# A change to a kernel

A Trainium2 kernel in raw Bass. Each change is traced through the code before it is run; then its result is given, and at the end why.

## The inputs

The reference program's inputs, by name, type and shape:

~~~text
L0_attn_x: float32 [2, 1024, 128]
L0_attn_wq: float32 [128, 128]
L0_attn_bq: float32 [128]
L0_attn_wk: float32 [128, 128]
L0_attn_bk: float32 [128]
L0_attn_wv: float32 [128, 128]
L0_attn_bv: float32 [128]
L0_attn_wo: float32 [128, 128]
L0_attn_bo: float32 [128]
L0_ffn_w1_w: float32 [512, 128]
L0_ffn_w1_s: float32 [512]
L0_ffn_w2_w: float32 [512, 128]
L0_ffn_w2_s: float32 [512]
L0_ffn_h1_w: float32 [512, 512]
L0_ffn_h1_s: float32 [512]
L0_ffn_h2_w: float32 [512, 512]
L0_ffn_h2_s: float32 [512]
L0_ffn_w3_w: float32 [128, 512]
L0_ffn_w3_s: float32 [128]
~~~

## The kernel

This version passes the check below. Parts that the changes do not touch are left out, as marked.

~~~python
from contextlib import ExitStack
import concourse.bass as bass
from concourse import mybir
ALU = mybir.AluOpType
# ... lines 5 to 10 stand in the diff
H, DH = 16, 8
HID = 512
TOK = B * L
SCALE = 1.0 / H ** 0.5
EPS = 1e-5
C = 512
NC_ = TOK // C
HG = 4
# ... lines 19 to 29 stand in the diff
TSTEP = 5
# ... lines 31 to 39 stand in the diff
MAX_BANK, PV_BANK, T_BANK = 2, 6, 7
JOB_BANKS = [0, 1, 6, 7]
WO_BANK, X1T_BANK, INEXACT_BANK = [2, 3, 6, 7], [5, 4, 6, 7], 4
GATE_BANK, GELU_BANK, W3_BANK = 0, 4, 0
SLICE = {"w1": 0, "w2": 1, "h1": 2, "h2": 2 + MT, "w3": 2 + 2 * MT}
SLICES = 3 + 2 * MT
WINDOWS = (2, 3, 4, 2)
FLAGGED = 8
ORDER = [("gate", 0), ("gate", 1), ("h1", 0), ("h1", 1), ("gate", 2), ("gate", 3)]
ORDER += [("h1", c) for c in (2, 3)] + [("h2", c) for c in range(NC_)]
RING = 4
MOVES = [(0, 0, 8), (1, 0, 6), (1, 6, 7), (1, 7, 8)]
# ... lines 52 to 58 stand in the diff
        def sb(name, shape, dt=F32):
# ... lines 60 to 65 stand in the diff
        wo_sb = wq_sb
        w_sb = sb("w_sb", [P, SLICES, HID])
        w_first = sb("w_first", [P, SLICES, HID], BF16)
        w_more = w_sb[:, :, :].rearrange("p n c -> p (n c)").bitcast(BF16)\
            .rearrange("p (n a c) -> p n a c", a=2, c=HID)
        w_left = sb("w_left", [P, HID])
        bq_sb, bk_sb = sb("bq_sb", [P, 1]), sb("bk_sb", [P, 1])
# ... lines 73 to 89 stand in the diff
        attn_c = xT_sb
        den_c = [sb(f"den_c{n}", [P, (u1 - u0) * C * HG // P]) for n, (_, u0, u1) in enumerate(MOVES)]
        v_sb = sb("v_sb", [P, G_ALL, KT, HG * DH])
        v_pad = sb("v_pad", [P, 2, KT, HG, 32])
# ... lines 94 to 101 stand in the diff
            .rearrange("p (n c) -> p n c", c=HID)
        ones = sb("ones", [P, 1], BF16)
        inexact = sb("inexact", [1, 1], mybir.dt.int32)
        z = sb("z", [P, 2, TILES, D])
        xr = z[:, :, :, :].rearrange("p s t d -> p s (t d)")
        any_more = sb("any_more", [1, 1])
        warmed = sb("warmed", [P, 1])
        stats, mv = sb("stats", [P, TILES, 6]), sb("mv", [P, 2, TILES, 2])
        veps, rstd, power = sb("veps", [P, 2, TILES]), sb("rstd", [P, 2, TILES]), sb("power", [P, TILES])
        ps = ctx.enter_context(nc.psum_tensor("ps", [P, 8, C], F32))
        ps_t = ps[:, T_BANK, :].bitcast(BF16)[:, 0:P]
        in_x = [sem(f"in_x{c}") for c in range(NC_)]
        in_k, in_q, in_v = sem("in_k"), sem("in_q"), sem("in_v")
        in_bk, in_bq = sem("in_bk"), sem("in_bq")
# ... lines 116 to 131 stand in the diff
        rows_in = [[sem(f"rows_in{s}{c}") for c in range(QC)] for s in range(2)]
        v_staged = sem("v_staged")
        max_scores = sem("max_scores")
        max_taken = sem("max_taken")
        msplit_step = sem("msplit_step")
        max_split = sem("max_split")
        max_turned = sem("max_turned")
        max_copied = sem("max_copied")
        mrow_in = [sem(f"mrow_in{s}") for s in range(2)]
# ... lines 141 to 181 left out
        def _(sp):
            xT_c = xT.rearrange("p (c t) -> c p t", c=NC_)
            sp.dma_start(xT_sb[:, 0:C], xT_c[0]).then_inc(in_x[0], 16)
            sp.dma_start(bk_sb[:], bk).then_inc(in_bk, 16)
            sp.dma_start(xT_sb[:, C:2 * C], xT_c[1]).then_inc(in_x[1], 16)
            sp.dma_start(bq_sb[:], bq).then_inc(in_bq, 16)
            sp.dma_start(wv_sb[:], wvT).then_inc(in_v, 16)
# ... lines 189 to 211 stand in the diff
                load_q(g, slot, 1)
# ... lines 213 to 251 stand in the diff
                sp.wait_ge(q_out[c], STORE_INC)
            for dst, src in ((w_sb[:, SLICE["w1"], :], w1T), (w_sb[:, SLICE["w2"], :], w2T),
                             (w_sb[:, SLICE["h1"]:SLICE["h1"] + MT, :], h1T.rearrange("(k p) o -> p k o", p=P)),
                             (w_sb[:, SLICE["h2"]:SLICE["h2"] + MT, :], h2T.rearrange("(k p) o -> p k o", p=P)),
                             (w_sb[:, SLICE["w3"], :].rearrange("p (k o) -> p k o", k=MT),
                              w3T.rearrange("(k p) o -> p k o", p=P))):
                sp.dma_start(dst, src).then_inc(in_w, 16)
            with sp.Fori(0, ITERS - 1) as i:
                load_max(i, 1)
                load_max(i, 2)
                sp.wait_ge(scores, i * (STEPS * HG) + STEPS * HG // 2)
# ... lines 263 to 265 left out
                sp.wait_ge(scores, i * (STEPS * HG) + STEPS * HG)
# ... lines 267 to 270 left out
            for dst, src in ((s3_bc[:], w3s.partition_broadcast(P)),
                             (s_sb["w1s"][:], w1s), (s_sb["w2s"][:], w2s),
                             (s_sb["h1s"][:], h1s), (s_sb["h2s"][:], h2s)):
                sp.dma_start(dst, src).then_inc(in_ffn, 16)
            def gather(n):
                b, u0, u1 = MOVES[n]
                sp.wait_ge(unit_out, b * 8 + u1)
                for j in range(HG):
                    row = attn[32 * j + DH:32 * j + DH + 1, b * 8 + u0:b * 8 + u1, :]
# ... lines 280 to 282 left out
            def spread(n):
                b, u0, u1 = MOVES[n]
                sp.wait_ge(den_ready, n + 1)
                g0, g1 = u0 // QC, (u1 + QC - 1) // QC
                t0, t1 = (0, L) if u1 - u0 >= QC else (u0 % QC * C, u0 % QC * C + C)
# ... lines 288 to 290 left out
                for g in range(g0, g1):
                    sp.dma_start(den[g * HG * DH:(g + 1) * HG * DH, b * L + t0:b * L + t1],
                                 dram[:, g - g0].unsqueeze(1).broadcast_to([HG, DH, t1 - t0]))\
                      .then_inc(den_back[n], 16)
            def move(n):
                b, u0, u1 = MOVES[n]
                sp.wait_ge(unit_out, b * 8 + u1)
                for g in range(u0 // QC, (u1 + QC - 1) // QC):
                    q0, q1 = max(u0, g * QC), min(u1, g * QC + QC)
                    for j in range(HG):
                        sp.dma_start(attn_c[(g * HG + j) * DH:(g * HG + j + 1) * DH,
                                            b * L + (q0 - g * QC) * C:b * L + (q1 - g * QC) * C],
                                     attn[32 * j:32 * j + DH, b * 8 + q0:b * 8 + q1, :]
# ... lines 304 to 320 left out
            def store(n, c, t0, t1):
                sp.wait_ge(out_ready, n + 1)
                at = bass.ds(c * TILES + t0, t1 - t0)
                sp.dma_start(out_t[:, at, :], xres[:, at, :]).then_inc(out_in, 16)
            with sp.Fori(0, NC_ - 1) as c:
                store(c, c, 0, TILES)
            for n, (c, t0, t1) in enumerate(PIECES):
# ... lines 328 to 330 left out
        def _(act):
            act.dma_start(wk_sb[:], wkT).then_inc(in_k, 16)
            act.dma_start(wq_sb[:], wqT).then_inc(in_q, 16)
            def warm(func):
                nc.scalar.activation(warmed[:], zeros[:, 0:1], func)
            act.wait_ge(zeros_set, 1)
            warm(ACT.Exp)
            act.wait_ge(in_bk, 16)
            for n, (name, c) in enumerate(JOBS):
# ... lines 340 to 350 stand in the diff
                    nc.scalar.activation(probs[:, k % 2, h, :], ps[:, ST_BANK[h], :], ACT.Exp,
                                         scale=SCALE).then_inc(exp_done, 1)
            attn_flat = arena[1][:, 0:2 * U_ALL * C].bitcast(F32)
            def copy_max(i, w):
                act.wait_ge(max_turned, i * PER + w + 1)
                nc.scalar.activation(mT[:, w % 2, :], ps_t, ACT.Copy).then_inc(max_copied, 1)
            def units(i, last):
                for k in range(STEPS):
                    if not (last and k == STEPS - 1):
                        exps(i, k + 1, (0, 1, 2))
                    if k % KT == KT - 1:
                        act.wait_ge(pv_done, i * STEPS + k + 1)
                        nc.scalar.activation(attn_flat[:, bass.ds(i * (PER * C) + k // KT * C, C)],
                                             ps[:, PV_BANK, :], ACT.Copy).then_inc(unit_out, 1)
                    if not (last and k == STEPS - 1):
                        exps(i, k + 1, (3,))
                    if k % KT == TSTEP and not (last and k // KT == PER - 1):
# ... lines 368 to 373 left out
            def first(order, name, c, m):
                at = order * MT + m
                act.wait_ge(tile_mm, at + 1)
                if name == "gate":
                    if c > 0 or m >= 2:
                        act.wait_ge(gated, c * MT + m - 1)
                    nc.scalar.activation(gate[:, m % 2, :], ps[:, GATE_BANK + 2 * (m % 2), :], ACT.Silu,
                                         scale=s_sb["w1s"][:, m:m + 1]).then_inc(tile_act, 1)
                else:
                    act.wait_ge(hid_ready, at - RING + 1)
                    nc.scalar.activation(hf[:, m % RING, :], ps[:, GELU_BANK + m % 2, :], ACT.Gelu,
                                         scale=s_sb[name + "s"][:, m:m + 1]).then_inc(tile_act, 1)
            def second(order, name, c, m):
# ... lines 387 to 390 left out
                nc.scalar.activation(hid[name == "h1"][:, 0, m, bass.ds(c * C, C)], hf[:, m % RING, :],
                                     ACT.Copy).then_inc(part1, 1)
            def third(order, name, c, m):
                act.wait_ge(left1, order * MT + m + 1)
                nc.scalar.activation(hid[name == "h1"][:, 1, m, bass.ds(c * C, C)], hf[:, m % RING, :],
                                     ACT.Copy).then_inc(part2, 1)
            def steps(tiles, arena_from=None):
# ... lines 398 to 412 left out
            steps([(order, name, c, m) for order, (name, c) in enumerate(ORDER[0:6]) for m in range(MT)],
                  ORDER.index(("h1", 0)) * MT)
            warm(ACT.Gelu)
            with act.Fori(2, NC_) as c:
                steps([(c + 4, "h1", c, m) for m in range(MT)])
            with act.Fori(0, NC_ - 1) as c:
                steps([(c + 8, "h2", c, m) for m in range(MT)])
            last = (len(ORDER) - 1, "h2", NC_ - 1)
            for m in range(MT):
                first(*last, m)
                second(*last, m)
                if m > 0:
                    third(*last, m - 1)
        @block.gpsimd
        def _(pool):
# ... lines 428 to 454 stand in the diff
            pool.wait_ge(ones_set, 4)
            def stage_v(g, slot):
                nc.gpsimd.tensor_copy(
                    v_pad[:, slot, :, :, 0:DH],
# ... lines 459 to 484 stand in the diff
                nc.gpsimd.tensor_tensor(first, w, none, ALU.add).then_inc(w_step, 1)
                pool.wait_ge(w_step, n * 4 + 1)
                nc.gpsimd.tensor_tensor(w_left[:], w, first, ALU.subtract).then_inc(w_step, 1)
                pool.wait_ge(w_step, n * 4 + 2)
                nc.gpsimd.tensor_tensor(second, w_left[:], none, ALU.add).then_inc(w_step, 1)
                pool.wait_ge(w_step, n * 4 + 3)
                nc.gpsimd.tensor_tensor(third, w_left[:], second, ALU.subtract).then_inc(w_step, 1)
# ... lines 492 to 501 left out
            def rstds(n, slot, k):
                pool.wait_ge(var_ready, n + 1)
                nc.gpsimd.tensor_scalar(veps[:, slot, 0:k], mv[:, slot, 0:k, 1], EPS, None, ALU.add)\
                  .then_inc(pow_step, 1)
                pool.wait_ge(pow_step, n + 1)
                nc.gpsimd.tensor_tensor(rstd[:, slot, 0:k], veps[:, slot, 0:k], power[:, 0:k], ALU.pow)\
                  .then_inc(rstd_ready, 1)
            def third_x1(c):
                pool.wait_ge(x1_split, 3 * c + 3)
                nc.gpsimd.tensor_tensor(x1T[:, 2, c * C:(c + 1) * C], xr[:, c % 2, :],
                                        x1T[:, 1, c * C:(c + 1) * C], ALU.subtract).then_inc(x1T_ready, 1)
            def thirds(order, name, c, tiles=MT):
                dst = hid[name == "h1"]
                for m in range(tiles):
                    pool.wait_ge(part2, order * MT + m + 1)
                    nc.gpsimd.tensor_tensor(dst[:, 2, m, bass.ds(c * C, C)], hf[:, m % RING, :],
                                            dst[:, 1, m, bass.ds(c * C, C)], ALU.subtract)\
                      .then_inc(hid_ready, 1)
            pool.wait_ge(in_w, 80)
            for w in range(PER):
                if w > 0:
                    split_max(ITERS - 1, w)
                if w == 1:
                    pool.wait_ge(in_mid, 48)
                    nc.gpsimd.tensor_tensor(xres[:], xres[:],
                                            bo_bc[:, :].unsqueeze(1).broadcast_to([P, TOK // P, D]),
                                            ALU.add).then_inc(xres_ready, 1)
# ... lines 529 to 544 left out
            with pool.Fori(2, NC_) as c:
                thirds(c + 4, "h1", c)
            thirds(8, "h2", 0)
            for c in range(1, NC_):
                thirds(c + 8, "h2", c, MT if c < NC_ - 1 else MT - 1)
                rstds(c + (NC_ - 1), (c - 1) % 2, TILES)
            for n, (c, t0, t1) in enumerate(PIECES):
# ... lines 552 to 571 stand in the diff
                dve.wait_ge(v_proj, c + 1)
                b, k0 = c // (NC_ // B), (c % (NC_ // B)) * TILES
                nc.vector.tensor_tensor(
                    v_sb[:, b * NG:(b + 1) * NG, k0:k0 + TILES, :],
                    ps[:, MAX_BANK + c, :].rearrange("p (t g e) -> p g t e", t=TILES, g=NG),
# ... lines 577 to 588 stand in the diff
                turn(0, t)
            with dve.Fori(0, ITERS - 1) as i:
                for k in range(STEPS):
                    turn(i, TURNS + LEAD + 2 * k)
                    turn(i, TURNS + LEAD + 2 * k + 1)
            def invert(n):
                dve.wait_ge(den_in[n], 64)
                nc.vector.reciprocal(den_c[n][:], den_c[n][:]).then_inc(den_ready, 1)
            def norm(c):
                if c == 0:
                    dve.wait_ge(den_back[0], 16 * NG)
                    dve.wait_ge(moved[0], MOVED[0])
                if c == QC:
                    dve.wait_ge(den_back[1], 16 * (NG - 1))
                    dve.wait_ge(moved[1], MOVED[1])
                if c >= QC:
                    dve.wait_ge(den_back[c], 16)
                    dve.wait_ge(moved[c], MOVED[c])
                at = slice(c * C, (c + 1) * C)
                nc.vector.tensor_tensor(attn_c[:, at], attn_c[:, at], den[:, at], ALU.mult)\
# ... lines 609 to 613 left out
            def statistics(n, slot, psum, add, scaled=False):
                tiles = add.shape[1]
                zc = z[:, slot, 0:tiles]
                psum = psum.rearrange("p (t d) -> p t d", t=tiles)
                if scaled:
                    nc.vector.tensor_tensor(zc, psum, s3_bc[:, :].unsqueeze(1).broadcast_to([P, tiles, D]),
                                            ALU.mult).then_inc(z_step, 1)
                    dve.wait_ge(z_step, n - (NC_ - 1))
                nc.vector.tensor_tensor(zc, zc if scaled else psum, add, ALU.add).then_inc(z_ready, 1)
# ... lines 623 to 627 left out
                for t in range(tiles):
                    ins = nc.vector.bn_aggr(mv[:, slot, t, :], stats[:, t, :])
                ins.then_inc(var_ready, 1)
            def normalize(n, slot, dst):
                dve.wait_ge(rstd_ready, n + 1)
                for t in range(dst.shape[1]):
                    ins = nc.vector.tensor_scalar(dst[:, t, :], z[:, slot, t, :], mv[:, slot, t, 0:1],
                                                  rstd[:, slot, t:t + 1], ALU.subtract, ALU.mult)
                return ins
            def first_stats(c):
# ... lines 638 to 642 left out
                statistics(c, c % 2, ps[:, WO_BANK[c], :], xres[:, c * TILES:(c + 1) * TILES, :])
            def first_apply(c):
                if c == 0:
                    dve.wait_ge(v_staged, G_ALL)
                normalize(c, c % 2, x1[:, c * TILES:(c + 1) * TILES, :]).then_inc(x1_ready, 1)
            def split_x1(c):
                at = slice(c * C, (c + 1) * C)
                bank = ps[:, X1T_BANK[c], :]
                dve.wait_ge(x1_turned, c + 1)
                nc.vector.tensor_copy(x1T[:, 0, at], bank).then_inc(x1_split, 1)
                dve.wait_ge(x1_split, 3 * c + 1)
                nc.vector.tensor_tensor(xr[:, c % 2, :], bank, x1T[:, 0, at], ALU.subtract)\
                  .then_inc(x1_split, 1)
                dve.wait_ge(x1_split, 3 * c + 2)
                nc.vector.tensor_copy(x1T[:, 1, at], xr[:, c % 2, :]).then_inc(x1_split, 1)
            def gate_tile(order, c, m):
                at = order * MT + m
                dve.wait_ge(tile_act, at + 1)
                if order > 0:
                    dve.wait_ge(hid_ready, at - RING + 1)
                nc.vector.scalar_tensor_tensor(
                    out=hf[:, m % RING, :], in0=ps[:, GATE_BANK + 2 * (m % 2) + 1, :],
                    scalar=s_sb["w2s"][:, m:m + 1], in1=gate[:, m % 2, :],
                    op0=ALU.mult, op1=ALU.mult).then_inc(gated, 1)
            def leave(order, name, c, m):
                dve.wait_ge(part1, order * MT + m + 1)
                nc.vector.tensor_tensor(hf[:, m % RING, :], hf[:, m % RING, :],
                                        hid[name == "h1"][:, 0, m, bass.ds(c * C, C)], ALU.subtract)\
                  .then_inc(left1, 1)
            def steps(chunks, between={}):
# ... lines 673 to 682 left out
            for k in range(STEPS):
                for t in (TURNS + LEAD + 2 * k, TURNS + LEAD + 2 * k + 1):
                    if t < PER * TURNS:
# ... lines 686 to 698 left out
            nc.vector.tensor_reduce(any_more[:], ps[0:1, INEXACT_BANK, :], AX.X, ALU.max)\
# ... lines 700 to 707 left out
            steps([(0, "gate", 0), (1, "gate", 1)], {MT: lambda: invert(3), MT + 2: lambda: norm(2)})
            norm(3)
            steps([(2, "h1", 0)],
# ... lines 711 to 713 left out
            steps([(3, "h1", 1), (4, "gate", 2), (5, "gate", 3)])
            with dve.Fori(2, NC_) as c:
                steps([(c + 4, "h1", c)])
            pieces = [(c, 0, TILES, W3_BANK + (c + 1) % 2, c % 2) for c in range(NC_ - 1)]
            pieces += [(c, t0, t1, W3_BANK + 2 + n, 1 - n) for n, (c, t0, t1) in enumerate(PIECES)]
            def last_stats(n):
                c, t0, t1, bank, slot = pieces[n]
                dve.wait_ge(w3_done, n + 1)
                statistics(n + NC_, slot, ps[:, bank, 0:(t1 - t0) * P],
                           x1[:, c * TILES + t0:c * TILES + t1, :], True)
            def last_apply(n):
                c, t0, t1, bank, slot = pieces[n]
                normalize(n + NC_, slot, xres[:, c * TILES + t0:c * TILES + t1, :]).then_inc(out_ready, 1)
            steps([(8, "h2", 0)])
            for c in (1, 2):
                steps([(c + 8, "h2", c)])
                last_stats(c - 1)
                last_apply(c - 1)
            steps([(11, "h2", 3)])
            at = slice((NC_ - 1) * C, NC_ * C)
            dve.wait_ge(left1, len(ORDER) * MT)
            nc.vector.tensor_copy(hid[0][:, 1, MT - 1, at], hf[:, (MT - 1) % RING, :]).then_inc(last_step, 1)
            dve.wait_ge(last_step, 1)
            nc.vector.tensor_tensor(hid[0][:, 2, MT - 1, at], hf[:, (MT - 1) % RING, :],
                                    hid[0][:, 1, MT - 1, at], ALU.subtract).then_inc(last_ready, 1)
# ... lines 739 to 744 left out
            last_apply(4)
        @block.tensor
        def _(pe):
            for n, (name, c) in enumerate(JOBS):
                pe.wait_ge(in_x[c], 16)
                if n == 0:
                    pe.wait_ge(in_k, 16)
# ... lines 752 to 758 stand in the diff
                    pe.wait_ge(in_v, 32)
                    for c in range(NC_):
                        pe.wait_ge(in_x[c], 16)
                        for t in range(TILES):
                            ins = nc.tensor.matmul(ps[:, MAX_BANK + c, t * P:(t + 1) * P],
                                                   xT_sb[:, c * C + t * P:c * C + (t + 1) * P], wv_sb[:],
# ... lines 765 to 771 stand in the diff
                    if t % TURNS == 0:
# ... lines 773 to 787 stand in the diff
                slot, qc = w // QC % 2, w % QC
                if k > 0 or h == 3:
                    pe.wait_ge(exp_done, i * (STEPS * HG) + k * HG + (1 - HG, 0, 3 - HG, 2)[h])
                if h == 2 and kt == TSTEP + 2 and not (last and w == PER - 1):
# ... lines 792 to 799 stand in the diff
                if kt == 0 and w % QC == 0:
                    pe.wait_ge(v_staged, i * (PER // QC) + w // QC + 1)
                pe.wait_ge(exp_done, i * (STEPS * HG) + k * HG + HG)
                for h in range(HG):
                    ins = nc.tensor.matmul(ps[32 * h:32 * h + 32, PV_BANK, :], v_pad[:, w // QC, kt, h, :],
                                           probs[:, k % 2, h, :], start=(kt == 0), stop=(kt == KT - 1),
                                           tile_position=(0, 32 * h))
# ... lines 807 to 816 stand in the diff
                busy(2)
                if t == TURNS + 2:
                    pe.wait_ge(ident_ready, 3)
                    turn_max(0, 0)
            busy(2)
            for h in range(HG):
                if h == 2:
# ... lines 824 to 826 left out
                score(0, 0, h)
            busy(3)
            def out_proj(c):
                pe.wait_ge(chunk_normed, c + 1)
                if c == 0:
                    pe.wait_ge(in_mid, 48)
                    pe.wait_ge(max_taken, U_ALL * TURNS)
                if c == 2:
                    pe.wait_ge(unit_out, U_ALL)
                for t in range(TILES):
                    at = slice(c * C + t * P, c * C + (t + 1) * P)
                    ins = nc.tensor.matmul(ps[:, WO_BANK[c], t * P:(t + 1) * P], attn_c[:, at], wo_sb[:],
                                           start=True, stop=True)
                ins.then_inc(wo_done, 1)
            def turn_x1(c):
# ... lines 842 to 844 left out
                for t in range(TILES):
                    ins = nc.tensor.transpose(ps[:, X1T_BANK[c], t * P:(t + 1) * P],
                                              x1[:, c * TILES + t, :], ident[:])
                ins.then_inc(x1_turned, 1)
            def count(n0, n1):
                pe.wait_ge(flagged, 1 if n0 == 0 else 2)
                for n in range(n0, n1):
                    ins = nc.tensor.matmul(ps[0:1, INEXACT_BANK, :], ones[:], nonzero[:, n - n0, :],
                                           start=(n == 0), stop=(n == SLICES - 1))
                ins.then_inc(counted, 1)
            BEHIND = {STEPS - 9: (out_proj, 0), STEPS - 8: (out_proj, 1),
                      STEPS - 7: (count, 0, FLAGGED), STEPS - 5: (count, FLAGGED, SLICES),
                      STEPS - 4: (turn_x1, 0), STEPS - 2: (turn_x1, 1)}
            def units(i, last):
                for k in range(STEPS):
# ... lines 860 to 877 stand in the diff
                    if last and k in BEHIND:
                        stage, *of = BEHIND[k]
                        stage(*of)
            with pe.Fori(0, ITERS - 1) as i:
                units(i, False)
            units(ITERS - 1, True)
            pe.wait_ge(inexact_set, 1)
            more_parts = pe.value_load(inexact[0:1, 0:1], min_val=0, max_val=1)
            def product_sums(dsts, ks, operands):
                def product(n, a, j, k, start, stop):
                    stationary, moving = operands(n, a, j, k)
                    return nc.tensor.matmul(dsts[n], stationary, moving, start=start, stop=stop)
                for n in range(len(dsts)):
                    for k in range(ks):
                        for j in range(PARTS):
                            if (k, j) != (ks - 1, PARTS - 1):
                                product(n, 0, j, k, k + j == 0, False)
                with pe.If(more_parts > 0):
                    for n in range(len(dsts)):
                        for a in range(1, PARTS):
                            for k in range(ks):
                                for j in range(PARTS):
                                    product(n, a, j, k, False, False)
                for n in range(len(dsts)):
                    ins = product(n, 0, PARTS - 1, ks - 1, False, True)
# ... lines 903 to 905 left out
            def gate_tile(c, m):
                if c > 0 or m >= 2:
                    pe.wait_ge(gated, c * MT + m - 1)
                cols, at = slice(m * P, (m + 1) * P), slice(c * C, (c + 1) * C)
                bank = GATE_BANK + 2 * (m % 2)
                product_sums([ps[:, bank, :], ps[:, bank + 1, :]], 1,
                             lambda n, a, j, k: (weight(a, SLICE[("w1", "w2")[n]], cols), x1T[:, j, at]))\
                    .then_inc(tile_mm, 1)
            def gelu_tile(order, name, c, m):
                cols, src = slice(m * P, (m + 1) * P), hid[name == "h2"]
                pe.wait_ge(tile_act, order * MT + m - 1)
                product_sums([ps[:, GELU_BANK + m % 2, :]], MT,
                             lambda n, a, j, k: (weight(a, SLICE[name] + k, cols),
                                                 src[:, j, k, bass.ds(c * C, C)]))\
# ... lines 920 to 943 left out
            def w3_products(c, bank, t0, t1):
                pe.wait_ge(hid_ready, min((c + 9) * MT, len(ORDER) * MT - 1))
                for t in range(t0, t1):
                    at = slice(c * C + t * P, c * C + (t + 1) * P)
                    ins = product_sums([ps[:, bank, (t - t0) * P:(t - t0 + 1) * P]], MT,
                                       lambda n, a, j, k: (hid[0][:, j, k, at],
                                                           weight(a, SLICE["w3"], slice(k * D, (k + 1) * D))))
# ... lines 951 to 958 left out
            for n, (c, t0, t1) in enumerate(PIECES):
                w3_products(c, W3_BANK + 2 + n, t0, t1)
def kernel(L0_attn_x, L0_attn_wq, L0_attn_bq, L0_attn_wk, L0_attn_bk, L0_attn_wv, L0_attn_bv,
# ... lines 962 to 970 left out
    x = np.ascontiguousarray(np.asarray(L0_attn_x).reshape(TOK, D))
# ... lines 972 to 975 left out
        "bq": columns(L0_attn_bq, 1), "bk": columns(L0_attn_bk, 1),
        "bv": np.ascontiguousarray(L0_attn_bv), "bo": np.ascontiguousarray(L0_attn_bo),
        "w1T": turned(L0_ffn_w1_w), "w2T": turned(L0_ffn_w2_w),
        "h1T": turned(L0_ffn_h1_w), "h2T": turned(L0_ffn_h2_w), "w3T": turned(L0_ffn_w3_w),
        "w1s": columns(L0_ffn_w1_s, MT), "w2s": columns(L0_ffn_w2_s, MT),
        "h1s": columns(L0_ffn_h1_s, MT), "h2s": columns(L0_ffn_h2_s, MT),
        "w3s": np.ascontiguousarray(L0_ffn_w3_s),
# ... lines 983 to 990 stand in the diff
    r = run_bass_kernel_spmd(nc, [{f"in_{n}": a for n, a in arrays.items()}], core_ids=[0])
    return r.results[0]["out"].reshape(B, L, D)
~~~

## The check

Each version is built for the chip and then run in the instruction-level simulator with its race detector on. The run must end, and the outputs must be finite and agree with the reference within bounds. A version can fail by a data race, a semaphore race, a deadlock, NaN or inf, wrong values, a read of memory that it has not written, or a refusal by the build. The simulator fills memory that was never written with NaN and refuses most reads of bytes that still belong to an earlier tile.

## Change 1, to the kernel above

~~~diff
--- before.py
+++ after.py
@@ -5,6 +5,7 @@
 ACT = mybir.ActivationFunctionType
 AX = mybir.AxisListType
 F32 = mybir.dt.float32
+F32R = mybir.dt.float32r
 BF16 = mybir.dt.bfloat16
 P = 128
 B, L, D = 2, 1024, 128
@@ -19,11 +20,15 @@
 NG = H // HG
 G_ALL = B * NG
 QC = L // C
+ARENA = 16512
 U_ALL = G_ALL * QC
 KT = L // P
 PARTS = 3
-ROWS = DH * PARTS * PARTS
+HALVES = 2
+ROWS = DH * HALVES * HALVES
 MROWS = ROWS + PARTS
+GROUP = 64
+PAIR = HG // 2
 QT = C // P
 TURNS = HG * QT
 LEAD = 7
@@ -31,9 +36,9 @@
 PER = 4
 STEPS = PER * KT
 ITERS = U_ALL // PER
-LOAD_INC = [16 * (PARTS + 1), 16 * PARTS]
-STORE_INC = 16 * PARTS
-MROW_INC = 16
+LOAD_INC = [16 * 6, 16 * 2]
+STORE_INC = 16 * HALVES
+MROW_INC = 32
 MT = HID // P
 TILES = C // P
 ST_BANK = [0, 1, 7, 1]
@@ -52,7 +57,8 @@
 MOVED = [16 * HG * ((u1 - u0 + QC - 1) // QC) for _, u0, u1 in MOVES]
 PIECES = [(3, 0, 2), (3, 2, 4)]
 JOBS = [("k", 0), ("k", 1), ("q", 0), ("q", 1), ("k", 2), ("k", 3), ("q", 2), ("q", 3)]
-DVE_JOBS = [0, 1, 2]
+def head_of(t):
+    return 2 * (t % 2) + t % TURNS // (2 * QT), t % TURNS // 2 % QT
 def build(nc, xT, x, wqT, wkT, wvT, woT, bq, bk, bv, bo, w1T, w2T, h1T, h2T, w3T,
           w1s, w2s, h1s, h2s, w3s, k_dram, q_dram, den_dram, out):
     with ExitStack() as ctx:
@@ -60,6 +66,7 @@
             return ctx.enter_context(nc.sbuf_tensor(name, shape, dt))
         def sem(name):
             return ctx.enter_context(nc.semaphore(name))
+        arena = [sb(f"arena{n}", [P, PARTS * MT * TOK], BF16) for n in range(2)]
         xT_sb = sb("xT_sb", [P, TOK])
         xres = sb("xres", [P, TOK // P, D])
         wq_sb, wk_sb, wv_sb = (sb(f"w{n}_sb", [P, D]) for n in "qkv")
@@ -73,17 +80,15 @@
         bv_bc, bo_bc, s3_bc = (sb(n, [P, D]) for n in ("bv_bc", "bo_bc", "s3_bc"))
         s_sb = {n: sb(f"{n}_sb", [P, MT]) for n in ("w1s", "w2s", "h1s", "h2s")}
         ident, ident_bf = sb("ident", [P, P]), sb("ident_bf", [P, P], BF16)
-        arena = [sb(f"arena{n}", [P, PARTS * MT * TOK], BF16) for n in range(2)]
         hid = [a[:, :].rearrange("p (i m t) -> p i m t", i=PARTS, m=MT) for a in arena]
-        qk = arena[0][:, 0:4 * HG * L]
-        qx = qk[:, 0:2 * HG * L].rearrange("p (s c h t) -> p s c h t", s=2, c=QC, h=HG)
-        kx = qk[:, 2 * HG * L:4 * HG * L].rearrange("p (s h t) -> p s h t", s=2, h=HG)
-        proj = arena[0][:, 4 * HG * L:].bitcast(F32).rearrange("p (n c) -> p n c", c=C)
+        qx = nc.alloc_sbuf_tensor_at("qx", [P, 2, QC, PAIR, C], F32R, offset=ARENA)
+        kx = nc.alloc_sbuf_tensor_at("kx", [P, 2, PAIR, L], F32R, offset=ARENA + 2 * QC * PAIR * C * 4)
+        low = arena[0][:, 8 * PAIR * L:].bitcast(F32).rearrange("p (n t) -> p n t", n=2)
         attn = arena[1][:, 0:2 * U_ALL * C].bitcast(F32).rearrange("p (u c) -> p u c", c=C)
         probs = arena[1][:, 2 * U_ALL * C:].bitcast(F32).rearrange("p (s h c) -> p s h c", s=2, h=HG)
         prt = sb("prt", [P, 2 * PARTS * TOK], BF16)
-        part = {n: prt[:, a * PARTS * TOK:(a + 1) * PARTS * TOK].rearrange("p (i t) -> p i t", i=PARTS)
-                for a, n in enumerate("qk")}
+        high = prt[:, 0:4 * TOK].bitcast(F32).rearrange("p (n t) -> p n t", n=2)
+        part = {n: (high[:, a], low[:, a]) for a, n in enumerate("qk")}
         den = prt[:, 0:2 * TOK].bitcast(F32)
         x1T = prt[:, 2 * TOK:5 * TOK].rearrange("p (i t) -> p i t", i=PARTS)
         gate = prt[:, 5 * TOK:6 * TOK].bitcast(F32).rearrange("p (s c) -> p s c", s=2)
@@ -94,8 +99,8 @@
         negmax = sb("negmax", [P, 2, TURNS])
         zeros = sb("zeros", [P, TURNS])
         mrest = sb("mrest", [P, TURNS])
-        mpart = sb("mpart", [P, 2, P // TURNS, TURNS], BF16)
-        mT = sb("mT", [P, 2, P], BF16)
+        mpart = sb("mpart", [P, 2, P], BF16)
+        mT = sb("mT", [P, 2, P])
         x1 = v_sb[:, :, :, :].rearrange("p g k e -> p (g k e)").rearrange("p (t d) -> p t d", d=D)
         hf = sb("hf", [P, RING, C])
         nonzero = hf[:, :, :].rearrange("p n c -> p (n c)").bitcast(BF16)\
@@ -116,16 +121,13 @@
         in_mid = sem("in_mid")
         in_ffn = sem("in_ffn")
         zeros_set = sem("zeros_set")
-        rows_set = [sem(f"rows_set{s}") for s in range(2)]
+        rows_set = sem("rows_set")
         ones_set = sem("ones_set")
         ident_ready = sem("ident_ready")
         job_done = sem("job_done")
         v_proj = sem("v_proj")
-        proj_ready = sem("proj_ready")
-        split_act = sem("split_act")
-        split_dve = sem("split_dve")
-        split_q1 = sem("split_q1")
-        split_pool = sem("split_pool")
+        split_high = sem("split_high")
+        split_low = sem("split_low")
         v_ready = sem("v_ready")
         k_out = [sem(f"k_out{b}") for b in range(B)]
         q_out = [sem(f"q_out{c}") for c in range(NC_)]
@@ -189,23 +191,26 @@
             for c in range(2, NC_):
                 sp.dma_start(xT_sb[:, c * C:(c + 1) * C], xT_c[c]).then_inc(in_x[c], 16)
             sp.dma_start(bv_bc[:], bv.partition_broadcast(P)).then_inc(in_v, 16)
-            def store_k(b, i):
-                sp.dma_start(k_dram[i, :, b * NG:(b + 1) * NG].rearrange("d g h t -> (g h) d t"),
-                             part["k"][:, i, b * L:(b + 1) * L]).then_inc(k_out[b], 16)
+            def store_k(b, j):
+                sp.dma_start(k_dram[j, :, b * NG:(b + 1) * NG].rearrange("d g h t -> (g h) d t"),
+                             part["k"][j][:, b * L:(b + 1) * L]).then_inc(k_out[b], 16)
             def store_q(c, i):
                 b, qc = c // QC, c % QC
                 sp.dma_start(q_dram[i, :, qc, b * NG:(b + 1) * NG].rearrange("d g h t -> (g h) d t"),
-                             part["q"][:, i, c * C:(c + 1) * C]).then_inc(q_out[c], 16)
+                             part["q"][i][:, c * C:(c + 1) * C]).then_inc(q_out[c], 16)
             def load_k(g, slot):
-                src = k_dram[:, :, bass.ds(g, 1)].rearrange("j d o h t -> o (j d) (h t)")
-                sp.dma_start(kx[0:ROWS, slot].rearrange("r h t -> r (h t)"),
-                             src.broadcast_to([PARTS, PARTS * DH, HG * L])).then_inc(rows_in[slot][0], 16)
+                for r in range(2):
+                    for j in range(HALVES):
+                        at = r * GROUP + j * HALVES * DH
+                        src = k_dram[j, :, bass.ds(g, 1), r * PAIR:(r + 1) * PAIR].rearrange("d o h t -> o d (h t)")
+                        sp.dma_start(kx[at:at + HALVES * DH, slot].bitcast(F32).rearrange("r h t -> r (h t)"),
+                                     src.broadcast_to([HALVES, DH, PAIR * L])).then_inc(rows_in[slot][0], 16)
             def load_q(g, slot, qc):
-                for i in range(PARTS):
-                    r = slice(DH * PARTS * i, DH * PARTS * (i + 1))
-                    src = q_dram[i, :, qc, bass.ds(g, 1)].rearrange("d o h t -> o d (h t)")
-                    sp.dma_start(qx[r, slot, qc].rearrange("r h t -> r (h t)"),
-                                 src.broadcast_to([PARTS, DH, HG * C])).then_inc(rows_in[slot][qc], 16)
+                for r in range(2):
+                    src = q_dram[:, :, qc, bass.ds(g, 1), r * PAIR:(r + 1) * PAIR]\
+                        .rearrange("i d o h t -> o (i d) (h t)")
+                    sp.dma_start(qx[r * GROUP:r * GROUP + ROWS, slot, qc].bitcast(F32).rearrange("r h t -> r (h t)"),
+                                 src.broadcast_to([HALVES, HALVES * DH, PAIR * C])).then_inc(rows_in[slot][qc], 16)
             def load_rows(g, slot):
                 load_k(g, slot)
                 load_q(g, slot, 0)
@@ -213,39 +218,36 @@
             def load_max(i, w):
                 slot, qc = w // QC % 2, w % QC
                 sp.wait_ge(max_copied, i * PER + w + 1)
-                sp.dma_start(qx[ROWS:MROWS, slot, qc, :, :].rearrange("i h t -> i (h t)"),
-                             mT[0:PARTS * TURNS, w % 2, :]).then_inc(mrow_in[w % 2], 16)
-            sp.wait_ge(rows_set[0], 1)
-            for i in range(PARTS):
-                if i == 0:
-                    sp.wait_ge(split_act, 2)
-                else:
-                    sp.wait_ge(split_dve, 4 + i)
-                store_k(0, i)
-            for i in range(PARTS):
-                if i == 0:
-                    sp.wait_ge(split_act, 3)
-                else:
-                    sp.wait_ge(split_dve, 7 + i)
-                store_q(0, i)
+                for r in range(2):
+                    sp.dma_start(qx[r * GROUP + ROWS:r * GROUP + MROWS, slot, qc].bitcast(F32)
+                                 .rearrange("i h t -> i (h t)"),
+                                 mT[PARTS * TURNS // 2 * r:PARTS * TURNS // 2 * (r + 1), w % 2, :])\
+                      .then_inc(mrow_in[w % 2], 16)
+            sp.wait_ge(split_high, 2)
+            store_k(0, 0)
+            sp.wait_ge(split_low, 2)
+            store_k(0, 1)
+            sp.wait_ge(split_high, 3)
+            store_q(0, 0)
+            sp.wait_ge(split_low, 3)
+            store_q(0, 1)
             sp.wait_ge(k_out[0], STORE_INC)
             load_k(0, 0)
             sp.wait_ge(q_out[0], STORE_INC)
             load_q(0, 0, 0)
-            sp.wait_ge(split_q1, 3)
-            for i in range(PARTS):
+            sp.wait_ge(split_low, 4)
+            for i in range(HALVES):
                 store_q(1, i)
             sp.wait_ge(q_out[1], STORE_INC)
             load_q(0, 0, 1)
-            sp.wait_ge(rows_set[1], 1)
             load_rows(1, 1)
             load_max(0, 0)
-            sp.wait_ge(split_pool, 2 * 3)
-            for i in range(PARTS):
-                store_k(1, i)
+            sp.wait_ge(split_low, 6)
+            for j in range(HALVES):
+                store_k(1, j)
             for c in range(QC):
-                sp.wait_ge(split_pool, (3 + c) * 3)
-                for i in range(PARTS):
+                sp.wait_ge(split_low, 7 + c)
+                for i in range(HALVES):
                     store_q(QC + c, i)
             sp.wait_ge(k_out[1], STORE_INC)
             for c in (2, 3):
@@ -340,11 +342,9 @@
                 if n == 2:
                     act.wait_ge(in_bq, 16)
                 act.wait_ge(job_done, n + 1)
-                nc.scalar.activation(proj[:, n, :], ps[:, JOB_BANKS[n % 4], :], ACT.Identity,
-                                     bias=(bq_sb if name == "q" else bk_sb)[:, 0:1]).then_inc(proj_ready, 1)
-                act.wait_ge(proj_ready, n + 1)
-                nc.scalar.activation(part[name][:, 0, c * C:(c + 1) * C], proj[:, n, :],
-                                     ACT.Copy).then_inc(split_act, 1)
+                nc.scalar.activation(part[name][0][:, c * C:(c + 1) * C].bitcast(F32R), ps[:, JOB_BANKS[n % 4], :],
+                                     ACT.Identity, bias=(bq_sb if name == "q" else bk_sb)[:, 0:1])\
+                  .then_inc(split_high, 1)
             def exps(i, k, heads=range(HG)):
                 for h in heads:
                     act.wait_ge(scores, i * (STEPS * HG) + k * HG + h + 1)
@@ -428,27 +428,18 @@
             nc.gpsimd.memset(zeros[:], 0.0).then_inc(zeros_set, 1)
             nc.gpsimd.memset(ones[:], 1.0).then_inc(ones_set, 1)
             none = zeros[:, 0:1].broadcast_to([P, C])
-            def split(n, steps, done):
-                name, c = JOBS[n]
-                at = slice(c * C, (c + 1) * C)
-                pool.wait_ge(split_act, n + 1)
-                nc.gpsimd.tensor_tensor(proj[:, n, :], proj[:, n, :], part[name][:, 0, at],
-                                        ALU.subtract).then_inc(steps, 1)
-                pool.wait_ge(steps, done + 1)
-                nc.gpsimd.tensor_tensor(part[name][:, 1, at], proj[:, n, :], none, ALU.add).then_inc(steps, 1)
-                pool.wait_ge(steps, done + 2)
-                nc.gpsimd.tensor_tensor(part[name][:, 2, at], proj[:, n, :], part[name][:, 1, at],
-                                        ALU.subtract).then_inc(steps, 1)
             nc.gpsimd.memset(ident[:], 1.0).then_inc(ident_ready, 1)
             pool.wait_ge(ident_ready, 1)
             nc.gpsimd.affine_select(out=ident[:], in_=ident[:], compare_op=ALU.is_equal, fill=0.0, base=0,
                                     pattern=[[-1, P]], channel_multiplier=1).then_inc(ident_ready, 1)
             pool.wait_ge(ident_ready, 2)
             nc.gpsimd.tensor_copy(ident_bf[:], ident[:]).then_inc(ident_ready, 1)
-            split(3, split_q1, 0)
-            pool.wait_ge(split_q1, 3)
-            nc.gpsimd.memset(kx[64:MROWS, 1, :, :], 1.0).then_inc(rows_set[1], 1)
-            pool.wait_ge(rows_set[1], 1)
+            pool.wait_ge(ident_ready, 3)
+            for slot in range(2):
+                for r in range(2):
+                    at = slice(r * GROUP + ROWS, (r + 1) * GROUP)
+                    nc.gpsimd.memset(kx[at, slot].bitcast(F32), 1.0).then_inc(rows_set, 1)
+                    pool.wait_ge(rows_set, slot * 2 + r + 1)
             nc.gpsimd.memset(power[:], -0.5).then_inc(ones_set, 1)
             nc.gpsimd.memset(v_pad[:], 1.0).then_inc(ones_set, 1)
             nc.gpsimd.memset(mpart[:], 0.0).then_inc(ones_set, 1)
@@ -459,26 +450,22 @@
                     v_sb[:, :, :, :].rearrange("p g k (h d) -> p (g k) h d", h=HG)[:, bass.ds(g * KT, KT), :, :]
                 ).then_inc(v_staged, 1)
             def split_max(i, w):
-                m, parts = negmax[:, w % 2, :], mpart[:, w % 2, :, :]
+                m, rest = (t.rearrange("p (r n) -> p r n", r=2) for t in (negmax[:, w % 2, :], mrest[:]))
+                none = zeros[:, :].rearrange("p (r n) -> p r n", r=2)
+                parts = mpart[:, w % 2, 0:PARTS * TURNS].rearrange("p (r i n) -> p i r n", r=2, i=PARTS)
                 done = i * (3 * PER) + 3 * w
                 pool.wait_ge(max_taken, i * (PER * TURNS) + w * TURNS + TURNS)
-                nc.gpsimd.tensor_tensor(parts[:, 0, :], m, zeros[:], ALU.add).then_inc(msplit_step, 1)
+                nc.gpsimd.tensor_tensor(parts[:, 0], m, none, ALU.add).then_inc(msplit_step, 1)
                 pool.wait_ge(msplit_step, done + 1)
-                nc.gpsimd.tensor_tensor(mrest[:], m, parts[:, 0, :], ALU.subtract).then_inc(msplit_step, 1)
+                nc.gpsimd.tensor_tensor(rest, m, parts[:, 0], ALU.subtract).then_inc(msplit_step, 1)
                 pool.wait_ge(msplit_step, done + 2)
-                nc.gpsimd.tensor_tensor(parts[:, 1, :], mrest[:], zeros[:], ALU.add)\
-                  .then_inc(msplit_step, 1)
+                nc.gpsimd.tensor_tensor(parts[:, 1], rest, none, ALU.add).then_inc(msplit_step, 1)
                 pool.wait_ge(msplit_step, done + 3)
-                nc.gpsimd.tensor_tensor(parts[:, 2, :], mrest[:], parts[:, 1, :], ALU.subtract)\
-                  .then_inc(max_split, 1)
-            split(4, split_pool, 0)
-            split(5, split_pool, 3)
+                nc.gpsimd.tensor_tensor(parts[:, 2], rest, parts[:, 1], ALU.subtract).then_inc(max_split, 1)
             pool.wait_ge(v_ready, 2)
             stage_v(0, 0)
             stage_v(1, 1)
             split_max(0, 0)
-            split(6, split_pool, 6)
-            split(7, split_pool, 9)
             pool.wait_ge(v_ready, NC_)
             def split_w(n):
                 w, first, second, third = w_sb[:, n, :], w_first[:, n, :], w_more[:, n, 0, :], w_more[:, n, 1, :]
@@ -552,20 +539,17 @@
                 rstds(n + 2 * NC_ - 1, 1 - n, t1 - t0)
         @block.vector
         def _(dve):
-            nc.vector.memset(kx[64:MROWS, 0, :, :], 1.0).then_inc(rows_set[0], 1)
             def split(n):
                 name, c = JOBS[n]
                 at = slice(c * C, (c + 1) * C)
-                done = 3 * DVE_JOBS.index(n)
-                dve.wait_ge(split_act, n + 1)
-                nc.vector.tensor_tensor(proj[:, n, :], proj[:, n, :], part[name][:, 0, at],
-                                        ALU.subtract).then_inc(split_dve, 1)
-                dve.wait_ge(split_dve, done + 1)
-                nc.vector.tensor_copy(part[name][:, 1, at], proj[:, n, :]).then_inc(split_dve, 1)
-                dve.wait_ge(split_dve, done + 2)
-                nc.vector.tensor_tensor(part[name][:, 2, at], proj[:, n, :], part[name][:, 1, at],
-                                        ALU.subtract).then_inc(split_dve, 1)
-            for n in DVE_JOBS:
+                dve.wait_ge(split_high, n + 1)
+                nc.vector.scalar_tensor_tensor(
+                    out=part[name][1][:, at].bitcast(F32R), in0=ps[:, JOB_BANKS[n % 4], :],
+                    scalar=(bq_sb if name == "q" else bk_sb)[:, 0:1], in1=part[name][0][:, at],
+                    op0=ALU.add, op1=ALU.subtract).then_inc(split_low, 1)
+            dve.wait_ge(in_bk, 16)
+            dve.wait_ge(in_bq, 16)
+            for n in range(4):
                 split(n)
             dve.wait_ge(in_v, 32)
             for c in range(NC_):
@@ -577,12 +561,15 @@
                     bv_bc[:, :].rearrange("p (g e) -> p g e", g=NG).unsqueeze(2)
                     .broadcast_to([P, NG, TILES, HG * DH]),
                     ALU.add).then_inc(v_ready, 1)
+            for n in range(4, len(JOBS)):
+                split(n)
             def turn(i, t):
                 dve.wait_ge(max_scores, i * (PER * TURNS) + t + 1)
                 if t % TURNS == 0 and t >= 2 * TURNS:
                     dve.wait_ge(max_split, i * PER + t // TURNS - 1)
                 bank = MAX_BANK + 2 * (t % 2)
-                nc.vector.tensor_reduce(negmax[:, t // TURNS % 2, t % TURNS:t % TURNS + 1],
+                h, q = head_of(t)
+                nc.vector.tensor_reduce(negmax[:, t // TURNS % 2, h * QT + q:h * QT + q + 1],
                                         ps[:, bank:bank + 2, :], AX.XY, ALU.max, negate=True)\
                   .then_inc(max_taken, 1)
             for t in range(TURNS + LEAD):
@@ -752,7 +739,7 @@
                 if n == 2:
                     pe.wait_ge(in_q, 16)
                 if n >= 4:
-                    pe.wait_ge(proj_ready, n - 3)
+                    pe.wait_ge(split_low, n - 3)
                 nc.tensor.matmul(ps[:, JOB_BANKS[n % 4], :], (wq_sb if name == "q" else wk_sb)[:],
                                  xT_sb[:, c * C:(c + 1) * C], start=True, stop=True).then_inc(job_done, 1)
                 if n == 3:
@@ -765,7 +752,8 @@
                                                    start=True, stop=True)
                         ins.then_inc(v_proj, 1)
             def turn(i, t, half):
-                slot, qc, h, q = t // (QC * TURNS) % 2, t // TURNS % QC, t % TURNS // QT, t % QT
+                slot, qc, (h, q) = t // (QC * TURNS) % 2, t // TURNS % QC, head_of(t)
+                at, h = slice(h // PAIR * GROUP, h // PAIR * GROUP + ROWS), h % PAIR
                 if half == 0:
                     if t >= 2:
                         pe.wait_ge(max_taken, i * (PER * TURNS) + t - 1)
@@ -773,15 +761,15 @@
                         inc = LOAD_INC[qc]
                         pe.wait_ge(rows_in[slot][qc], i * inc + (t // (PER * TURNS) + 1) * inc)
                 ins = nc.tensor.matmul(ps[:, MAX_BANK + 2 * (t % 2) + half, :],
-                                       qx[0:ROWS, slot, qc, h, q * P:(q + 1) * P],
-                                       kx[0:ROWS, slot, h, half * C:(half + 1) * C], start=True, stop=True)
+                                       qx[at, slot, qc, h, q * P:(q + 1) * P],
+                                       kx[at, slot, h, half * C:(half + 1) * C], start=True, stop=True)
                 if half == 1:
                     ins.then_inc(max_scores, 1)
             def turn_max(i, w):
                 pe.wait_ge(max_split, i * PER + w + 1)
                 if w > 0:
                     pe.wait_ge(exp_done, i * (STEPS * HG) + ((w - 1) * KT + TSTEP + 1) * HG + 3)
-                nc.tensor.transpose(ps_t, mpart[:, w % 2, :, :].rearrange("p i t -> p (i t)"), ident_bf[:])\
+                nc.tensor.transpose(ps_t, mpart[:, w % 2, :], ident_bf[:])\
                   .then_inc(max_turned, 1)
             def score(i, k, h, last=False):
                 w, kt = k // KT, k % KT
@@ -792,8 +780,9 @@
                     pe.wait_ge(max_copied, i * PER + w + 2)
                 if kt == 0 and h == 0:
                     pe.wait_ge(mrow_in[w % 2], i * (PER // 2 * MROW_INC) + (w // 2 + 1) * MROW_INC)
-                nc.tensor.matmul(ps[:, ST_BANK[h], :], kx[0:MROWS, slot, h, kt * P:(kt + 1) * P],
-                                 qx[0:MROWS, slot, qc, h, :], start=True, stop=True)\
+                at = slice(h // PAIR * GROUP, h // PAIR * GROUP + MROWS)
+                nc.tensor.matmul(ps[:, ST_BANK[h], :], kx[at, slot, h % PAIR, kt * P:(kt + 1) * P],
+                                 qx[at, slot, qc, h % PAIR, :], start=True, stop=True)\
                   .then_inc(scores, 1)
             def product(i, k):
                 w, kt = k // KT, k % KT
@@ -807,10 +796,11 @@
                 ins.then_inc(pv_done, 1)
             def busy(n):
                 for _ in range(n):
-                    nc.tensor.matmul(ps[:, PV_BANK, :], part["k"][:, 0, 0:P], part["k"][:, 0, 0:C],
-                                     start=True, stop=True)
+                    nc.tensor.matmul(ps[:, PV_BANK, :], part["k"][0][:, 0:P // 2].bitcast(BF16),
+                                     part["k"][0][:, 0:C // 2].bitcast(BF16), start=True, stop=True)
             pe.wait_ge(v_ready, NC_)
-            pe.wait_ge(proj_ready, len(JOBS))
+            pe.wait_ge(split_low, len(JOBS))
+            pe.wait_ge(rows_set, 4)
             for t in range(TURNS + LEAD):
                 turn(0, t, 0)
                 turn(0, t, 1)
@@ -860,18 +850,22 @@
                     more = not (last and k == STEPS - 1)
                     t = TURNS + LEAD + 2 * k
                     end = PER * TURNS if last else 2 * PER * TURNS
-                    for h in (0, 1, 2):
-                        if more:
-                            score(i, k + 1, h, last)
-                    product(i, k)
+                    if more:
+                        score(i, k + 1, 0, last)
                     if t < end:
                         turn(i, t, 0)
                     if more:
-                        score(i, k + 1, 3)
+                        score(i, k + 1, 1, last)
                     if t < end:
                         turn(i, t, 1)
+                    if more:
+                        score(i, k + 1, 2, last)
+                    product(i, k)
                     if t + 1 < end:
                         turn(i, t + 1, 0)
+                    if more:
+                        score(i, k + 1, 3)
+                    if t + 1 < end:
                         turn(i, t + 1, 1)
                     if k % KT == TSTEP and not (last and k // KT == PER - 1):
                         turn_max(i, k // KT + 1)
@@ -983,8 +977,8 @@
     }
     nc = bacc.Bacc("TRN2", target_bir_lowering=False, num_devices=1)
     args = {n: nc.dram_tensor(f"in_{n}", a.shape, F32, kind="ExternalInput").ap() for n, a in arrays.items()}
-    k_dram = nc.dram_tensor("parts_k", (PARTS, DH, G_ALL, HG, L), BF16, kind="Internal").ap()
-    q_dram = nc.dram_tensor("parts_q", (PARTS, DH, QC, G_ALL, HG, C), BF16, kind="Internal").ap()
+    k_dram = nc.dram_tensor("parts_k", (HALVES, DH, G_ALL, HG, L), F32, kind="Internal").ap()
+    q_dram = nc.dram_tensor("parts_q", (HALVES, DH, QC, G_ALL, HG, C), F32, kind="Internal").ap()
     den_dram = nc.dram_tensor("den", (B, HG, NG, L), F32, kind="Internal").ap()
     out = nc.dram_tensor("out", (TOK, D), F32, kind="ExternalOutput").ap()
     build(nc, k_dram=k_dram, q_dram=q_dram, den_dram=den_dram, out=out, **args)
~~~

### Trace

1. The hunks in order:
 - Constants: `HALVES = 2`, `ROWS = 32`, `MROWS = 35`, `GROUP = 64`, `PAIR = 2`, `LOAD_INC = [96, 32]`, `STORE_INC = 32`, `MROW_INC = 32`. `head_of(t)` is new.
 - Buffers: `arena` is allocated first. `qx` and `kx` become F32R tensors at fixed offsets over `arena[0]`. `low`, `high` and `part` replace `proj` and the bf16 parts. `mpart` is flat and `mT` is F32.
 - Semaphores: one `rows_set`; `split_high` and `split_low` replace five others.
 - sync: new stores, row loads and max-row loads.
 - scalar: projection goes straight to `part[name][0]`.
 - gpsimd: `split` is removed, there are four `kx` memsets, and `split_max` is reordered.
 - vector: one-step `split`; `turn` writes `negmax` through `head_of`.
 - tensor: `turn` and `score` use row groups 0 and 64; `busy`, the waits and the step order change.
 - DRAM: `k_dram` and `q_dram` become F32 with two halves.

2. Overlay bytes. `arena[0]` holds 3·4·2048 = 24576 bf16, which is 49152 bytes. `qx` is 2·2·2·512·4 = 16384 bytes and `kx` is 2·2·1024·4 = 16384. `low` starts at bf16 element 8·2·1024 = 16384, byte 32768, and takes 2·2048·4 = 16384, ending at 49152. The pieces are disjoint inside the arena if it starts at `ARENA = 16512`. The allocator's base is not printed, so that point cannot be settled here. `high` uses 4·2048 of `prt`'s 6·2048 elements.

3. Projection. Scalar waits `job_done >= n + 1`, reads the job bank and increments `split_high`. Vector waits `split_high >= n + 1` before reading the same bank, so the two engines do not collide there. Does the next matmul into that bank wait for both? For n = 4, `pe.wait_ge(split_low, n - 3)` asks for 1, which follows both reads of job 0; n = 7 asks for 4. Vector's jobs 4 to 7 stand after the V additions, which need `v_proj`, issued by tensor after job 3. No cycle arises. Biases are covered by the waits on `in_bk` and `in_bq`.

4. Stores. Batch 0 of k needs jobs 0 and 1: `split_high >= 2` and `split_low >= 2`. q chunks 0 and 1 are jobs 2 and 3: 3 and 4. Batch 1 of k is jobs 4 and 5: `split_low >= 6`. q chunks 2 and 3 are jobs 6 and 7: `7 + c` gives 7 and 8. Each store group issues two DMAs, 32 in all, matching `STORE_INC`.

5. Row loads. `load_k` issues 2·2 = 4 DMAs and `load_q` 2, so `rows_in[slot][0]` gains 96 and `[1]` gains 32, as `LOAD_INC` says. Row j·16 + i·8 + d holds k half j, and q half i from `(i d)` broadcast over j. Both sides pair correctly. The casting rule of the DMA page is avoided by `.bitcast(F32)` on the F32R side.

6. The ones rows. The memsets cover partitions 32–63 and 96–127 in both slots, and tensor waits `rows_set >= 4`. Rows 32–34 and 96–98 of `qx` come from `mT` under `mrow_in`; two DMAs per unit give 32.

7. Row groups in PSUM. Different row tiles must not write one bank and quadrant together. In `turn`, even t uses group 0 and banks 2–3, odd t group 64 and banks 4–5. In `score`, h = 1 and h = 3 share bank 1 from different groups. For h = 3 the wait is `k * HG + 2` exps, which includes h = 1 of this step; for h = 1 it is `k * HG`, including h = 3 of the previous one. Scalar's completion therefore separates the writers.

8. Step order. `product(i, k)` follows score h = 2 and still precedes score h = 3. Scalar's exps of heads 0–2 of k + 1 need only scores already issued, then `pv_done`, then head 3. The score at `kt == TSTEP + 2` waits for a copy from `turn_max`, which was issued one step earlier. No cycle is found.

9. Does `head_of` visit every (h, q)? `QT = C // P = 4`, `TURNS = HG * QT = 16`, `QC = L // C = 2`. The function returns `t % TURNS // 2 % QC` for q, hence a value modulo 2. By hand:
 - t = 0: h 0, q 0. t = 1: h 2, q 0. t = 2: h 0, q 1. t = 3: h 2, q 1.
 - t = 4: h 0, q 0 again. t = 5: h 2, q 0. t = 6: h 0, q 1. t = 7: h 2, q 1.
 - t = 8: h 1, q 0. t = 14: h 1, q 1. t = 15: h 3, q 1.
 Each of the sixteen turns lands on one of eight pairs, twice. q = 2 and q = 3 never occur; modulo 4 would have visited each once.

10. What follows on vector. The write is `negmax[:, t // TURNS % 2, h * QT + q:h * QT + q + 1]`. With q in {0, 1} the written columns are 0, 1, 4, 5, 8, 9, 12, 13. Columns 2, 3, 6, 7, 10, 11, 14, 15 receive nothing, in either slot and for any i. The old line wrote `t % TURNS`, all sixteen.

11. Does anything else write `negmax`? The setup on gpsimd fills `zeros`, `ones`, `ident`, `kx`, `power`, `v_pad` and `mpart`; vector no longer starts with a memset, and the old one was for `kx`. No printed line fills `negmax`, and it is a separate `sb` tensor, not a view over a written one.

12. Who reads it first? `split_max(0, 0)` waits `max_taken >= 16`, which is reached since the count is per turn, then runs `tensor_tensor(parts[:, 0], m, none, ALU.add)`. Here `m` is all of `negmax[:, 0, :]` viewed as (2, 8). The read covers the eight unwritten columns on every partition. The count hides the gap rather than closing it.

13. Downstream, those bytes are NaN. They would enter `mpart`, be transposed through the identity into `mT`, and reach the `qx` max rows, the scores and the exponentials. Unwritten columns thus also make NaN on the way, but only after the read itself.

14. Remaining place: `busy` reads `part["k"][0]` as bf16 halves. The source is written under `split_high`, and tensor waits `split_low >= 8` first; PV results from it are overwritten by `start=(kt == 0)`.

15. Weighing. The semaphore counts, row layouts and bank order hold in the printed lines; the arena's base remains unseen. The modulo by `QC` in `head_of` is certain on every schedule, and is met at the first gpsimd read of `negmax`. The forecast is a read of never-written SBUF bytes in `split_max(0, 0)`, with NaN as the neighbouring form of the same fault.

Verdict before the run: it reads memory that it has not written, or goes out of bounds (chance of passing: 3 in 100).

### Result

The version passed the check. It also gave the right result on a Trainium2 chip.

## Why change 1 passed

A near version failed with a data race:

~~~text
RaceCondition: Serialization hazard (Pool instruction with Q7 core 2 writing SBUF partitions 32-47 then Pool instruction with Q7 core 0 writing SBUF partitions 32-47): the earlier instruction is Pool instruction #10 and engine Pool is only synchronized with Pool instructions through #9 when the current instruction issues; two Q7 cores both reading, or both writing, the same 16 SBUF partitions at the same time can corrupt data and hang the Pool engine (seen on trn2 hardware). Make the Pool engine wait for the earlier instruction's completion before it issues the current one.
Earlier instruction:
[cut]
~~~

From that version to this one:

~~~diff
--- before.py
+++ after.py
@@ -435,8 +435,10 @@
             pool.wait_ge(ident_ready, 2)
             nc.gpsimd.tensor_copy(ident_bf[:], ident[:]).then_inc(ident_ready, 1)
+            pool.wait_ge(ident_ready, 3)
             for slot in range(2):
                 for r in range(2):
                     at = slice(r * GROUP + ROWS, (r + 1) * GROUP)
                     nc.gpsimd.memset(kx[at, slot].bitcast(F32), 1.0).then_inc(rows_set, 1)
+                    pool.wait_ge(rows_set, slot * 2 + r + 1)
             nc.gpsimd.memset(power[:], -0.5).then_inc(ones_set, 1)
             nc.gpsimd.memset(v_pad[:], 1.0).then_inc(ones_set, 1)
~~~

The place most easily broken is the gpsimd setup, where instructions starting at partition 0 now meet memsets starting at 32 and 96. Q7 cores are counted from an operand's start partition. In `nc.gpsimd.tensor_copy(ident_bf[:], ident[:])` core 2 writes partitions 32–47. In `nc.gpsimd.memset(kx[at, slot].bitcast(F32), 1.0)` with r = 0, core 0 writes the same 32–47. `pool.wait_ge(ident_ready, 3)` keeps them apart, since the copy makes the third increment.

The near version lacks that wait, and its message names that pattern, core 2 then core 0 on 32–47. The instruction text is cut, so the copy as #10 is likely, not printed.

`pool.wait_ge(rows_set, slot * 2 + r + 1)` reaches 4 after the last memset. It separates these memsets from `nc.gpsimd.memset(power[:], -0.5)`, which starts at 0 again. No run of a version without only this line is shown.

The deciding rule, that two cores must not both write the same 16 partitions at once, comes from the message. The Trainium skill's GPSIMD page adds that consecutive Pool instructions are no barrier between cores.

In the earlier kernel `split(3, split_q1, 0)` and `pool.wait_ge(split_q1, 3)` stood between the copy and the memset starting at 64. The change removed them.

The trace in hindsight. Step 9 went wrong by misquoting. The printed line ends `t % TURNS // 2 % QT`, not `% QC`. With `QT` = 4, t = 4 gives h 0, q 2 and t = 6 gives h 0, q 3; the sixteen turns reach sixteen different pairs. So `h * QT + q` covers columns 0 to 15, and steps 10, 12 and 13 and the finding in step 15 fall with it. Step 11 is right that no other printed line fills `negmax`, but `turn` alone writes every column. Comparing the quotation with the diff would have shown this before the run. Step 13's NaN, named as a second form of the fault, is absent too.

Step 6 visited the right memsets but checked only `rows_set >= 4` on tensor. It never set them beside their Pool neighbours, nor asked which waits left with the removed `split(3, split_q1, 0)`. Start partitions 0, 32 and 96 are all printed there. The two waits that close the danger, on `ident_ready` and `rows_set`, went unmentioned.

To carry over. Before running an index function by hand, compare the copied expression with the printed one, name by name.
